# A change to a kernel

A Trainium2 kernel in raw Bass. Each change is traced through the code before it is run; then its result is given, and at the end why.

## The inputs

From the reference program:

~~~python
kernel_name = 'mk_conv_attn_hybrid_d2_conv_nhwc128_r4_824e5c'
~~~

The reference program's inputs, by name, type and shape:

~~~text
x: float32 [16, 16, 16, 32]
L0_conv_w_qkv: float32 [32, 384]
L0_conv_w_out: float32 [128, 32]
L0_conv_b_out: float32 [32]
L0_conv_g_ln: float32 [32]
L0_conv_b_ln: float32 [32]
L1_attn_Wq: float32 [32, 32]
L1_attn_Wk: float32 [32, 32]
L1_attn_Wv: float32 [32, 32]
L1_ffn_W: float32 [32, 32]
L1_ffn_V: float32 [32, 32]
L1_ffn_gamma: float32 [32]
L1_ffn_beta: float32 [32]
~~~

## The kernel

This version passes the check below. Parts that the changes do not touch are left out, as marked.

~~~python
from contextlib import ExitStack
import numpy as np
import concourse.bass as bass
from concourse import mybir
ALU = mybir.AluOpType
ACT = mybir.ActivationFunctionType
F32 = mybir.dt.float32
BF16 = mybir.dt.bfloat16
I32 = mybir.dt.int32
AX_X = mybir.AxisListType.X
P = 128
def conv_attn_rnn(nc, x, w_qkv, w_out, b_out, g_ln, b_ln, w_q, w_k, w_v, w_ffn, v_ffn, gamma, beta, out):
    B, HH, WW, C = x.shape
    T = HH * WW
    G = P // C
    R = B // G
    HALVES = T // P
    HEADS = w_out.shape[0] // C
    TW = HALVES * P
    TB = G * HALVES
    ATTN_SCALE = float(C) ** -0.5
    MASKED = -1e30
    EPS = 1e-5
    assert (P, G, R, HALVES, HEADS) == (128, 4, 4, 2, 4)
    STRIDE = 4
    CHUNKS = T // STRIDE
    WARM = 12
    LEAD = -(-WARM // STRIDE)
    STEPS = WARM + STRIDE
    CHAINS = 2
    RPC = R // CHAINS
    KEEP = {"inputs": 6, "input 1": 1, "input 2": 2, "value weights": 2,
            "queries 0": 2, "queries 1": 1, "keys 0": 2, "keys 1": 1,
            "projection 1": 3, "weights 0": 3, "turn 2": 3, "projection 2": 2,
            "second turns": 15, "second turn": 3, "batch statistics": 4, "scan": 9}
    AGREE = 2.0 ** -20
    with ExitStack() as ctx:
        def sb(name, shape, dt=F32):
            return ctx.enter_context(nc.sbuf_tensor(name, shape, dt))
        def sem(name):
            return ctx.enter_context(nc.semaphore(name))
        bank = [ctx.enter_context(nc.psum_tensor(f"bank{i}", [P, 512], F32)) for i in range(8)]
        x_tok = sb("x_tok", [P, HALVES, R, G, C])
        wqk4 = sb("wqk4", [P, 2 * P])
# ... lines 45 to 59 left out
        small_bd = sb("small_bd", [P, 5, G, C])
        wvT_bd = sb("wvT_bd", [P, P])
        wT_bd = sb("wT_bd", [P, P])
        vT_bd = sb("vT_bd", [P, P])
        score_bd = sb("score_bd", [P, P])
        table_in = sb("table_in", [P, 1])
        idle_b = sb("idle_b", [P, 512], BF16)
        ident = sb("ident", [P, P])
        ident_b = sb("ident_b", [P, P], BF16)
        rep_id = sb("rep_id", [C, G, C])
        negid_b = sb("negid_b", [P, P], BF16)
        blockmask = sb("blockmask", [P, HEADS, C])
        groupavg = sb("groupavg", [P, G, C])
        ones_f = sb("ones_f", [P, 1])
        halfneg = sb("halfneg", [P, 8])
        sel32 = sb("sel32", [P, 8, P], BF16)
        sel4 = sb("sel4", [P, G, P], BF16)
        sel8 = sb("sel8", [P, 8, P], BF16)
        mask_ts = sb("mask_ts", [P, P], BF16)
# ... lines 79 to 91 left out
        eqk = sb("eqk", [P, R, G, 512])
# ... lines 93 to 117 left out
        psum_r = sb("psum_r", [P, R, G * HALVES])
        attn = sb("attn", [P, R, G * HALVES, C])
        t2 = sb("t2", [P, R, G * HALVES, C])
        tn2T = sb("tn2T", [P, R, TW])
        wxT = sb("wxT", [P, R, TW])
        bn_stats = sb("bn_stats", [P, R, 6])
        bn_mv = sb("bn_mv", [P, 2])
        bn_sc = sb("bn_sc", [P, 8])
        wxn = sb("wxn", [P, STRIDE, R, CHUNKS])
        ys = sb("ys", [P, R, CHUNKS, STRIDE])
        warm = sb("warm", [P, WARM, R, CHUNKS])
        out_tok = sb("out_tok", [P, R, G, HALVES, C])
        diff = sb("diff", [P, R, CHUNKS - 1])
        worst = sb("worst", [P, 2])
        again = sb("again", [1, 1], I32)
        state = sb("state", [P, R, STRIDE])
        s_x = [sem(f"s_x{r}") for r in range(R)]
        s_wraw = sem("s_wraw")
        s_wsmall = sem("s_wsmall")
        s_rep = sem("s_rep")
        s_wqk4 = sem("s_wqk4")
# ... lines 139 to 173 left out
        s_sqin = [sem(f"s_sqin{n}") for n in range(3)]
# ... lines 175 to 195 left out
        s_attn = sem("s_attn")
# ... lines 197 to 201 left out
        s_bnin = sem("s_bnin")
        s_bnsc = sem("s_bnsc")
        s_bnp = sem("s_bnp")
        s_bnve = sem("s_bnve")
        s_bnrs = sem("s_bnrs")
        s_wxn = sem("s_wxn")
        s_pre = [sem(f"s_pre{c}") for c in range(CHAINS)]
        s_y = [sem(f"s_y{c}") for c in range(CHAINS)]
        s_yT = sem("s_yT")
        s_fin = sem("s_fin")
        s_stored = sem("s_stored")
        s_worst = sem("s_worst")
        s_votes = sem("s_votes")
        s_flag = sem("s_flag")
        s_mm = sem("s_mm")
        s_state = sem("s_state")
        s_kept = sem("s_kept")
        def place(s):
            at = (s - WARM) // STRIDE
            return (s - WARM) % STRIDE, at, max(0, -at)
        def step_by_step(engine):
            engine.wait_ge(s_flag, 1)
            return engine.If(engine.value_load(again[0:1, 0:1], min_val=0, max_val=P) > 0)
        xbank = [bank[4], bank[5], bank[6], bank[5]]
        assert R == 4
        tbank = [bank[4], bank[5], bank[5], bank[5]]
        vbank = [bank[7], bank[7], bank[7], bank[5]]
        wbank = [bank[4], bank[4], bank[4], bank[7]]
        def neg_banks(r):
            return (bank[7], bank[7]) if r == 0 else (bank[5], bank[5])
        block = ctx.enter_context(nc.Block())
        @block.sync
        def _(sp):
            def load(r):
                for h in range(HALVES):
                    sp.dma_start(x_tok[:, h, r],
                                 x.rearrange("b (h q) w c -> h (q w) b c", h=HALVES)[h, :, G * r:G * (r + 1)])\
                        .then_inc(s_x[r], 16)
            load(0)
            sp.dma_start(w_raw[:, 0:3 * P], w_qkv).then_inc(s_wraw, 16)
            load(1)
            load(2)
            sp.dma_start(wout_sb[:], w_out).then_inc(s_wout, 16)
            sp.dma_start(brow[C:C + 1, :], b_out.rearrange("(a c) -> a c", a=1)).then_inc(s_wout, 16)
            load(3)
            sp.dma_start(gln_bc[:], g_ln.partition_broadcast(P)).then_inc(s_lnp, 16)
            sp.dma_start(bln_bc[:], b_ln.partition_broadcast(P)).then_inc(s_lnp, 16)
            for n, w in enumerate((w_q, w_k, w_v, w_ffn, v_ffn)):
                sp.dma_start(w_raw[:, 3 * P + n * C:3 * P + (n + 1) * C], w).then_inc(s_wsmall, 16)
            for n, w in enumerate((gamma, beta)):
                at = 3 * P + 5 * C + n
                sp.dma_start(w_raw[:, at:at + 1], w.rearrange("(c a) -> c a", a=1)).then_inc(s_wsmall, 16)
            def store(time):
                for r in range(R):
                    sp.wait_ge(s_fin, time * R + r + 1)
                    sp.dma_start(out.rearrange("b (h q) w c -> (q w) (b h) c", h=HALVES)[:, TB * r:TB * (r + 1)],
                                 out_tok[:, r].rearrange("p g h c -> p (g h) c")).then_inc(s_stored, 16)
            store(0)
            with step_by_step(sp):
                store(1)
                sp.wait_ge(s_stored, 2 * 16 * R)
            sp.wait_ge(s_stored, 16 * R)
        @block.gpsimd
        def _(pool):
            count = [0]
            def link(ins):
                count[0] += 1
                ins.then_inc(s_pool, 1)
                pool.wait_ge(s_pool, count[0])
            def select(t, op, fill, base, pattern, mult=1):
                return pool.affine_select(out=t, in_=t, compare_op=op, fill=fill, base=base,
                                          pattern=pattern, channel_multiplier=mult)
            link(pool.memset(ident[:], 0.0))
            select(ident[:], ALU.not_equal, 1.0, 0, [[-1, P]]).then_inc(s_ident, 1)
            link(pool.memset(rep_id[:], 0.0))
            select(rep_id[:], ALU.not_equal, 1.0, 0, [[0, G], [-1, C]]).then_inc(s_ident, 1)
            link(pool.memset(halfneg[:], -0.5))
            link(pool.memset(sel32[:], 0.0))
            def gn(r):
                pool.wait_ge(s_gnve, r + 1)
                pool.tensor_tensor(gn_rs[:, r:r + 1], gn_ve[:, r:r + 1], halfneg[:, 0:1], ALU.pow).then_inc(s_gnrs, 1)
            def gn_cast(r):
                pool.wait_ge(s_xnT, r + 1)
                pool.tensor_copy(xnT_b[:, r], xnT[:, r]).then_inc(s_xnTb, 1)
# ... lines 286 to 288 left out
            link(pool.memset(sel4[:], 0.0))
            select(sel4[:], ALU.not_equal, 1.0, 0, [[-1, G], [0, P]]).then_inc(s_const, 1)
            gn(2)
            gn_cast(1)
            link(pool.memset(blockmask[:], 1.0))
            link(select(blockmask[:], ALU.is_ge, 0.0, 0, [[-C, HEADS], [0, C]]))
            select(blockmask[:], ALU.is_ge, 0.0, C - 1, [[C, HEADS], [0, C]], -1).then_inc(s_const, 1)
            gn(3)
            gn_cast(2)
            gn_cast(3)
            pool.wait_ge(s_lnp, 32)
            for r in range(R):
                pool.wait_ge(s_x[r], 16 * HALVES)
                pool.tensor_tensor(xb[:, r].rearrange("p (h g) c -> p h g c", h=HALVES), x_tok[:, :, r],
                                   bln_bc[:, None, None, :].broadcast_to([P, HALVES, G, C]), ALU.add).then_inc(s_xb, 1)
            link(pool.memset(sel8[:], 0.0))
            link(select(sel8[:], ALU.not_equal, 1.0, 0, [[-1, 8], [0, P]]))
            link(pool.memset(mask_ts[:], 0.0))
            link(select(mask_ts[:], ALU.is_ge, MASKED, 0, [[-1, P]]))
            link(pool.memset(mask_st[:], 0.0))
            link(select(mask_st[:], ALU.is_ge, MASKED, 0, [[1, P]], -1))
            link(pool.memset(groupavg[:], 0.0))
            for g in range(G - 1):
                link(select(groupavg[:], ALU.not_equal, 1.0 / G, -C * g, [[0, G], [-1, C]]))
            select(groupavg[:], ALU.not_equal, 1.0 / G, -C * (G - 1), [[0, G], [-1, C]]).then_inc(s_const, 1)
            def heads(r):
                pool.wait_ge(s_z4, G * (r + 1))
                link(pool.tensor_tensor(z4[:, r, :, 0:2 * C], z4[:, r, :, 0:2 * C], z4[:, r, :, 2 * C:4 * C], ALU.add))
                pool.tensor_tensor(z[:, r], z4[:, r, :, 0:C], z4[:, r, :, C:2 * C], ALU.add).then_inc(s_z, 1)
                pool.wait_ge(s_z, r + 1)
                link(pool.tensor_tensor(zg[:, r], z[:, r], gln_bc[:, None, :].broadcast_to([P, 8, C]), ALU.mult))
            def power(n, r):
                pool.wait_ge(s_ve[n], r + 1)
                pool.tensor_tensor(ln_rs[:, n, r], ln_ve[:, n, r], halfneg[:], ALU.pow).then_inc(s_rs[n], 1)
                if n == 0:
                    pool.wait_ge(s_rs[0], r + 1)
                    link(pool.tensor_tensor(zg[:, r], zg[:, r],
                                            ln_rs[:, 0, r][:, :, None].broadcast_to([P, G * HALVES, C]), ALU.mult))
                    pool.tensor_tensor(t1[:, r], zg[:, r], xb[:, r], ALU.add).then_inc(s_t1, 1)
            heads(0)
            pool.wait_ge(s_xb, R)
# ... lines 330 to 336 left out
            heads(3)
            power(1, 2)
            power(0, 3)
            power(1, 3)
            for r in range(2):
                power(2, r)
            pool.wait_ge(s_bnve, 1)
            pool.tensor_tensor(bn_sc[:, 1:2], bn_sc[:, 0:1], halfneg[:, 0:1], ALU.pow).then_inc(s_bnrs, 1)
            pool.memset(state[:, :, 0:STRIDE - 1], 0.0).then_inc(s_kept, 1)
            with step_by_step(pool):
                with pool.Fori(0, CHUNKS) as j:
                    pool.wait_ge(s_state, (j + 1) * STRIDE + 1)
                    pool.tensor_copy(ys[:, :, bass.ds(j, 1), :], state[:, :, None, :]).then_inc(s_kept, 1)
        @block.scalar
        def _(act):
            def evac(dst, src, ready, n, done):
                act.wait_ge(ready, n)
                act.copy(dst, src).then_inc(done, 1)
            evac(wqk4[:], bank[0][:, 0:2 * P], s_rep, 1, s_wqk4)
            def xn1_out(r):
                evac(xn1[:, r, :, :, 0:C], xbank[r][:, 0:256].rearrange("p (h g c) -> p h g c", h=2, g=G),
                     s_xnk, r + 1, s_xn1)
            def exp_a(r):
                for g in range(G):
                    act.wait_ge(s_qk, r * G + g + 1)
                    act.activation(eqk[:, r, g], bank[g][:], ACT.Exp).then_inc(s_expA, 1)
            def square(n, src, r):
                act.wait_ge(s_sqin[n], r + 1)
                act.activation(sq[:, n % 2, r], src[:, r], ACT.Square).then_inc(s_sq[n], 1)
            def square_z(r):
                act.wait_ge(s_z, r + 1)
                act.activation(sq[:, 0, r], z[:, r], ACT.Square).then_inc(s_sq[0], 1)
            def gram_out(r):
                evac(gram[:, r], bank[4][0:C + 1, :], s_gram, r + 1, s_gramS)
            def turned(r):
                evac(tnT[:, r], tbank[r][:, 0:TW], s_T, r + 1, s_tnT)
                evac(tnT_b[:, r], tbank[r][:, 0:TW], s_T, r + 1, s_tnTb)
            def projected(r):
                evac(uT_b[:, r], bank[6][:, 0:TW], s_u, r + 1, s_uTb)
                evac(uT[:, r], bank[6][:, 0:TW], s_u, r + 1, s_uT)
                evac(v1[:, r, :, :, 0:C], bank[6][:, 256:512].rearrange("p (h g c) -> p h g c", h=2, g=G),
                     s_u, r + 1, s_v1)
            def values_out(r):
                evac(pvT[:, r], vbank[r][:].rearrange("p (b t) -> p b t", b=2), s_pv, 2 * (r + 1), s_pvT)
            def exp_b(r):
                for g in range(G):
                    act.wait_ge(s_st, r * G + g + 1)
                    act.activation(probsT[:, r, g], bank[g][:, 0:3 * P], ACT.Exp).then_inc(s_expB, 1)
            def turned_2(r):
                evac(tn2T[:, r], wbank[r][:, 0:TW], s_T2, r + 1, s_tn2T)
            def ffn_out(r):
                if r == R - 1:
                    act.wait_ge(s_bnst, R)
                evac(wxT[:, r], wbank[r][:, 0:TW], s_wx, r + 1, s_wxS)
            def deviation(r):
                act.wait_ge(s_ve[2], r + 1)
                act.activation(ln_sd[:, r], ln_ve[:, 2, r], ACT.Sqrt).then_inc(s_sd, 1)
            def square_1(r):
                square(1, tc[:, 0], r)
            def square_2(r):
                square(2, tc[:, 1], r)
# ... lines 398 to 443 left out
            turned_2(2)
            ffn_out(2)
            turned_2(3)
            ffn_out(3)
            act.activation(table_in[:], halfneg[:, 0:1], ACT.Sigmoid)
            for s in range(STEPS):
                m, at, j0 = place(s)
                for c in range(CHAINS):
                    rr = slice(c * RPC, (c + 1) * RPC)
                    dst = warm[:, s, rr, j0:] if s < WARM else ys[:, rr, :, s - WARM]
                    if s == 0:
                        if c == 0:
                            act.wait_ge(s_rows, 2)
                        act.wait_ge(s_bnsc, 1)
                        act.wait_ge(s_wxS, R)
                        act.activation(dst, wxT[:, rr].rearrange("p r (j m) -> p m r j", m=STRIDE)[:, m, :, 0:CHUNKS - j0],
                                       ACT.Sigmoid, bias=bn_sc[:, 6:7], scale=bn_sc[:, 4:5]).then_inc(s_y[c], 1)
                        continue
                    else:
                        act.wait_ge(s_pre[c], s)
                        src = bank[2 * c + s % 2][:, 0:RPC * CHUNKS].rearrange("p (r j) -> p r j", r=RPC)[:, :, j0:]
                    act.activation(dst, src, ACT.Sigmoid).then_inc(s_y[c], 1)
            with step_by_step(act):
                with act.Fori(0, CHUNKS) as j:
                    act.wait_ge(s_kept, j + 1)
                    for m in range(STRIDE):
                        act.wait_ge(s_mm, j * STRIDE + (m + 1))
                        act.activation(state[:, :, m], bank[m % 4][:, 0:R], ACT.Sigmoid).then_inc(s_state, 1)
        @block.vector
        def _(dve):
            count = [0]
            def link(ins):
                count[0] += 1
                ins.then_inc(s_dve, 1)
                dve.wait_ge(s_dve, count[0])
# ... lines 479 to 489 left out
            def gn_stats_of(r):
                dve.wait_ge(s_xT, r + 1)
                link(dve.bn_stats(gn_stats[:, r], xbank[r][:, 0:TW]))
                link(dve.bn_aggr(gn_mv[:, r], gn_stats[:, r]))
                dve.tensor_scalar(gn_ve[:, r:r + 1], gn_mv[:, r, 1:2], EPS, None, ALU.add).then_inc(s_gnve, 1)
            def gn_apply(r):
                dve.wait_ge(s_gnrs, r + 1)
                dve.tensor_scalar(xnT[:, r], xbank[r][:, 0:TW], gn_mv[:, r, 0:1], gn_rs[:, r:r + 1],
                                  ALU.subtract, ALU.mult).then_inc(s_xnT, 1)
            def weights_1():
                dve.wait_ge(s_const, 2)
# ... lines 501 to 507 left out
                dve.tensor_tensor(wout_bd[:], wout_c[:, None, :].broadcast_to([P, HEADS, C]), blockmask[:],
                                  ALU.mult).then_inc(s_wprep, 1)
                link(dve.tensor_reduce(bsum[C:C + 1, :], brow[C:C + 1, :], AX_X, ALU.add))
                link(dve.tensor_scalar(bsum[C:C + 1, :], bsum[C:C + 1, :], 1.0 / C, None, ALU.mult))
                dve.tensor_scalar(proj[C:C + 1, 0:C], brow[C:C + 1, :], bsum[C:C + 1, 0:1], None, ALU.subtract)
                dve.memset(proj[C:C + 1, P:P + 1], 1.0)
            def weights_2():
                dve.wait_ge(s_wpe, 1)
                dve.tensor_copy(wv_t[:], bank[7][:, 0:C]).then_inc(s_wev, 1)
            def weights_3():
                dve.wait_ge(s_wpe, 2)
                dve.tensor_copy(proj[0:C, 0:P], bank[7][0:C, 0:P]).then_inc(s_wev, 1)
            def weights_4():
                dve.wait_ge(s_small4, 1)
                dve.tensor_tensor(small_bd[:], small4[:, 0:5 * C].rearrange("p (n c) -> p n c", n=5)[:, :, None, :]
                                  .broadcast_to([P, 5, G, C]), blockmask[:, None].broadcast_to([P, 5, G, C]),
                                  ALU.mult).then_inc(s_wprep, 1)
            def weights_5():
                dve.wait_ge(s_wpe, 3)
                dve.tensor_scalar(score_bd[:], bank[7][:, 0:P], ATTN_SCALE, None, ALU.mult)
                dve.tensor_copy(wvT_bd[:], bank[7][:, P:2 * P])
                dve.tensor_copy(wT_bd[:], bank[7][:, 2 * P:3 * P])
                dve.tensor_copy(vT_bd[:], bank[7][:, 3 * P:4 * P]).then_inc(s_wev, 1)
                dve.memset(v1[:, :, :, :, C + 1:], 0.0)
                dve.memset(v1[:, :, :, :, C:C + 1], 1.0)
                dve.memset(warm[:, :, :, 0:LEAD], 0.0).then_inc(s_rows, 1)
            def max_a(r):
                for g in range(G):
                    dve.wait_ge(s_maxA, r * G + g + 1)
                    dve.tensor_reduce(qmax_b[:, r, :, g, :],
                                      bank[g][:, 0:256].rearrange("p (h e d) -> p h e d", h=2, d=C), AX_X, ALU.max)
                    dve.tensor_reduce(kmax_b[:, r, g:g + 1], bank[g][:, 256:512], AX_X, ALU.max).then_inc(s_redA, 1)
            def shift_a(r):
                dve.wait_ge(s_negA, r + 1)
                dve.tensor_copy(qshift[0:32, r], neg_banks(r)[0][0:32, 384:])
                dve.tensor_copy(kshift[0:G, r], neg_banks(r)[1][0:G, 256:384]).then_inc(s_shA, 1)
            def contexts(r):
                m = [bank[5 + half][:, 0:272].rearrange("p (g n) -> p g n", g=2) for half in range(2)]
                for half in range(2):
                    dve.wait_ge(s_ctx, 2 * r + half + 1)
                    ins = dve.reciprocal(ksum_r[:, r, 2 * half:2 * half + 2], m[half][:, :, P])
                link(ins)
# ... lines 550 to 555 left out
            def heads(r, gs):
                for g in gs:
                    dve.wait_ge(s_out, r * G + g + 1)
                    o = bank[(7, 4)[g % 2]][:, 0:264].rearrange("p (h n) -> p h n", h=2)
                    rq = qsum_r[:, r, g].rearrange("p (h e) -> p h e", h=2)
                    link(dve.reciprocal(rq, o[:, :, P:P + HEADS]))
                    dve.tensor_tensor(z4[:, r].rearrange("p (h g) (e c) -> p g h e c", h=2, e=HEADS)[:, g],
                                      o[:, :, 0:P].rearrange("p h (e c) -> p h e c", e=HEADS),
                                      rq[:, :, :, None].broadcast_to([P, 2, HEADS, C]), ALU.mult).then_inc(s_z4, 1)
            def bc(t):
                return t[:, :, None].broadcast_to([P, G * HALVES, C])
            def variance(n, r):
                dve.wait_ge(s_sq[n], r + 1)
                link(dve.tensor_reduce(ln_sum[:, n, r], sq[:, n % 2, r], AX_X, ALU.add))
                dve.tensor_scalar(ln_ve[:, n, r], ln_sum[:, n, r], 1.0 / C, EPS, ALU.mult, ALU.add).then_inc(s_ve[n], 1)
            def center(n, src, r):
                link(dve.tensor_reduce(ln_mean[:, n, r], src[:, r], AX_X, ALU.add))
                link(dve.tensor_scalar(ln_mean[:, n, r], ln_mean[:, n, r], 1.0 / C, None, ALU.mult))
                dve.tensor_tensor(tc[:, n - 1, r], src[:, r], bc(ln_mean[:, n, r]), ALU.subtract).then_inc(s_sqin[n], 1)
            def normalize(n, r):
                if n == 2 and r >= 2:
                    dve.wait_ge(s_sd, r - 1)
                    link(dve.reciprocal(ln_rs[:, n, r], ln_sd[:, r]))
                else:
                    dve.wait_ge(s_rs[n], r + 1)
                dve.tensor_tensor(tn[:, n - 1, r].rearrange("p h g c -> p (h g) c"), tc[:, n - 1, r],
                                  bc(ln_rs[:, n, r]), ALU.mult).then_inc(s_tn[n - 1], 1)
            def gain(r):
                dve.wait_ge(s_t1, r + 1)
                center(1, t1, r)
            def max_b(r):
                for g in range(G):
                    dve.wait_ge(s_maxB, r * G + g + 1)
                    dve.tensor_reduce(smax_b[:, r, 0, g:g + 1], bank[g][:, 0:P], AX_X, ALU.max)
                    dve.tensor_reduce(smax_b[:, r, 1, g:g + 1], bank[g][:, P:3 * P], AX_X, ALU.max).then_inc(s_redB, 1)
            def shift_b(r):
                dve.wait_ge(s_negB, r + 1)
                dve.tensor_copy(sshift[0:8, r], bank[5][0:8, 0:P]).then_inc(s_shB, 1)
            def attend(r):
                dve.wait_ge(s_pvk, r + 1)
                pv = vbank[r][:].rearrange("p (k n) -> p k n", n=2 * C)
                link(dve.reciprocal(psum_r[:, r], pv[:, :, C]))
                dve.tensor_tensor(attn[:, r], pv[:, :, 0:C], bc(psum_r[:, r]), ALU.mult).then_inc(s_attn, 1)
            def add_attention(r):
                dve.wait_ge(s_attn, r + 1)
                link(dve.tensor_tensor(t2[:, r], attn[:, r], t1[:, r], ALU.add))
                center(2, t2, r)
            def wx_stats(r):
                dve.wait_ge(s_wx if r == R - 1 else s_wxS, r + 1)
                dve.bn_stats(bn_stats[:, r], wbank[r][:, 0:TW] if r == R - 1 else wxT[:, r]).then_inc(s_bnst, 1)
            gn_stats_of(0)
            dve.wait_ge(s_wqk4, 1)
# ... lines 608 to 688 left out
            wx_stats(1)
            normalize(2, 3)
            wx_stats(2)
            wx_stats(3)
            dve.wait_ge(s_bnst, R)
            link(dve.bn_aggr(bn_mv[:], bn_stats[:].rearrange("p r n -> p (r n)")))
            dve.scalar_tensor_tensor(out=bn_mv[:, 1:2], in0=bn_mv[:, 0:1], scalar=bn_mv[:, 0:1], in1=bn_mv[:, 1:2],
                                     op0=ALU.mult, op1=ALU.add).then_inc(s_bnin, 1)
            dve.wait_ge(s_bnp, 1)
            dve.tensor_scalar(bn_sc[:, 2:3], bank[6][:, 0:1], -1.0, None, ALU.mult)
            link(dve.tensor_scalar(bn_sc[:, 3:4], bank[6][:, 1:2], EPS, None, ALU.add))
            dve.scalar_tensor_tensor(out=bn_sc[:, 0:1], in0=bank[6][:, 0:1], scalar=bn_sc[:, 2:3],
                                     in1=bn_sc[:, 3:4], op0=ALU.mult, op1=ALU.add).then_inc(s_bnve, 1)
            dve.wait_ge(s_bnrs, 1)
            link(dve.tensor_tensor(bn_sc[:, 4:5], bn_sc[:, 1:2], gam4, ALU.mult))
            dve.scalar_tensor_tensor(out=bn_sc[:, 6:7], in0=bn_sc[:, 4:5], scalar=bn_sc[:, 2:3], in1=bet4,
                                     op0=ALU.mult, op1=ALU.add).then_inc(s_bnsc, 1)
            dve.wait_ge(s_bnsc, 1)
            dve.wait_ge(s_wxS, R)
            for s in range(1, STRIDE + 1):
                m = place(s)[0]
                dve.tensor_scalar(wxn[:, m], wxT[:].rearrange("p r (j m) -> p m r j", m=STRIDE)[:, m],
                                  bn_sc[:, 4:5], bn_sc[:, 6:7], ALU.mult, ALU.add).then_inc(s_wxn, 1)
            def residual(time):
                for r in range(R):
                    dve.wait_ge(s_yT, time * R + r + 1)
                    dve.tensor_tensor(
                        out_tok[:, r].rearrange("p g h c -> p h g c"),
                        bank[4 + r][:, 0:TW].rearrange("p (h g c) -> p h g c", h=HALVES, g=G),
                        t2[:, r].rearrange("p (h g) c -> p h g c", h=HALVES), ALU.add).then_inc(s_fin, 1)
            dve.memset(state[:, :, STRIDE - 1:], 0.0).then_inc(s_state, 1)
            residual(0)
            link(dve.tensor_tensor(diff[:], warm[:, WARM - 1, :, 1:], ys[:, :, 0:CHUNKS - 1, STRIDE - 1], ALU.subtract))
            link(dve.tensor_tensor(diff[:], diff[:], diff[:], ALU.mult))
            link(dve.tensor_reduce(worst[:, 0:1], diff[:].rearrange("p r j -> p (r j)"), AX_X, ALU.max))
            dve.tensor_scalar(worst[:, 1:2], worst[:, 0:1], AGREE ** 2, None, ALU.is_gt).then_inc(s_worst, 1)
            dve.wait_ge(s_votes, 1)
            dve.tensor_copy(again[:], bank[0][0:1, 0:1]).then_inc(s_flag, 1)
            with step_by_step(dve):
                dve.wait_ge(s_stored, 16 * R)
                residual(1)
        @block.tensor
        def _(pe):
            def rows(t, g):
                return t[C * g:C * (g + 1)]
            def keep_awake(place_of_wait, at=7):
                for _ in range(KEEP[place_of_wait]):
                    pe.matmul(bank[at][:], idle_b[:, 0:P], idle_b[:], start=True, stop=True)
            rep = rep_id[:].rearrange("p g c -> p (g c)")
            def x_in(r):
                pe.wait_ge(s_x[r], 16 * HALVES)
                if r == 3:
                    pe.wait_ge(s_xn1, 2)
                for h in range(HALVES):
                    ins = pe.transpose(xbank[r][:, h * P:(h + 1) * P], x_tok[:, h, r].rearrange("p g c -> p (g c)"),
                                       ident[:])
                ins.then_inc(s_xT, 1)
            def x_back(r):
                pe.wait_ge(s_xnT, r + 1)
                for h in range(HALVES):
                    ins = pe.transpose(xbank[r][:, h * P:(h + 1) * P], xnT[:, r, h * P:(h + 1) * P], ident[:])
                ins.then_inc(s_xnk, 1)
            def value_weights():
                pe.transpose(bank[7][:, 0:C], w_raw[:, 2 * P:3 * P], ident[0:C, 0:C]).then_inc(s_wpe, 1)
            def projection():
                pe.wait_ge(s_wev, 1)
                pe.wait_ge(s_wprep, 1)
                pe.matmul(bank[7][0:C, 0:P], wv_t[:], wout_bd[:].rearrange("p h c -> p (h c)"),
                          start=True, stop=True).then_inc(s_wpe, 1)
            def small_rows():
                pe.wait_ge(s_wsmall, 16 * 7)
                pe.wait_ge(s_wev, 2)
                pe.matmul(bank[7][:, 0:5 * C + 2], rep, w_raw[:, 3 * P:], start=True, stop=True).then_inc(s_rep, 1)
            def small_blocks():
                pe.wait_ge(s_wprep, 2)
                bd = [small_bd[:, n].rearrange("p g c -> p (g c)") for n in range(5)]
                pe.matmul(bank[7][:, 0:P], bd[0], bd[1], start=True, stop=True)
                for n in range(3):
                    ins = pe.transpose(bank[7][:, (n + 1) * P:(n + 2) * P], bd[2 + n], ident[:])
                ins.then_inc(s_wpe, 1)
            def max_a(r):
# ... lines 770 to 778 left out
                for g in range(G):
                    pe.matmul(bank[g][:, 256:512], rows(wqk4_b, g)[:, P:2 * P], rows(xnT_b, g)[:, r, :],
                              start=True, stop=True).then_inc(s_maxA, 1)
            def neg_a(r):
                if r == 0:
                    pe.wait_ge(s_wev, 1)
                if r == 1:
                    pe.wait_ge(s_xn1, R)
                pe.wait_ge(s_redA, G * (r + 1))
                pe.matmul(neg_banks(r)[0][0:32, 384:], qmax_b[:, r].rearrange("p h g e -> p (h g e)"), negid_b[:],
                          start=True, stop=True)
                pe.matmul(neg_banks(r)[1][0:G, 256:384], kmax_b[:, r], negid_b[:], start=True, stop=True).then_inc(s_negA, 1)
            def queries(r):
                for g in range(G):
                    if r == 0 and g % 2 == 0:
                        pe.wait_ge(s_xn1, 1)
                        keep_awake("queries 0", at=4)
                    if r == 1 and g % 2 == 0:
                        pe.wait_ge(s_xn1, 3)
                        keep_awake("queries 1", at=6)
                    pe.wait_ge(s_redA, r * G + g + 1)
                    pe.matmul(bank[g][:, 0:256], rows(wqk4, g)[:, 0:P], rows(xnT, g)[:, r, :],
                              start=True, stop=True)
            def keys(r, h):
                if r + h <= 1:
                    keep_awake(f"keys {r}", at=(4, 6)[r])
                for g in range(G):
                    pe.matmul(bank[g][:, 256 + h * P:256 + (h + 1) * P], rows(xnT, g)[:, r, h * P:(h + 1) * P],
                              rows(wqk4, g)[:, P:2 * P], start=False, stop=True, skip_group_check=True)
# ... lines 808 to 832 left out
            def contexts(r):
                pe.wait_ge(s_gramS, r + 1)
                if r == 0:
                    pe.wait_ge(s_wev, 2)
                for g in range(G):
                    ins = pe.matmul(bank[5 + g // 2][:, 136 * (g % 2):136 * (g % 2) + P + 1],
                                    gram[:, r, g * P:(g + 1) * P], proj[:], start=True, stop=True)
                    if g % 2:
                        ins.then_inc(s_ctx, 1)
            def outs(r, gs):
                if r == 0 and gs and gs[0] == 0:
                    pe.wait_ge(s_wev, 3)
                for g in gs:
# ... lines 846 to 853 left out
                    ins.then_inc(s_out, 1)
            def turn(r):
                if r == 0:
                    pe.wait_ge(s_z4, 2 * G)
# ... lines 858 to 897 left out
            def neg_b(r):
                pe.wait_ge(s_redB, G * (r + 1))
                if r:
                    pe.wait_ge(s_tnTb, r + 1)
                pe.matmul(bank[5][0:8, 0:P], smax_b[:, r].rearrange("p h g -> p (h g)"), negid_b[:],
                          start=True, stop=True).then_inc(s_negB, 1)
            def scores(r, ks):
                if ks == 0:
                    pe.wait_ge(s_uT, r + 1)
                for g in range(G):
                    pe.wait_ge(s_redB, r * G + g + 1)
                    pe.matmul(bank[g][:, 256 * ks:256 * ks + TW - ks * P], rows(tnT, g)[:, r, ks * P:(ks + 1) * P],
                              rows(uT, g)[:, r, ks * P:TW], start=(ks == 0), stop=True,
                              skip_group_check=(ks == 1))
            def masks(r):
                for g in range(G):
                    for ks in range(HALVES):
                        pe.matmul(bank[g][:, 256 * ks:256 * ks + P], ident_b[:], mask_st[:],
                                  start=False, stop=True, skip_group_check=True)
            def shifts_b(r):
                pe.wait_ge(s_shB, r + 1)
                for g in range(G):
                    for ks in range(HALVES):
                        for qs in range(ks, HALVES):
                            at = 256 * ks + (qs - ks) * P
                            ins = pe.matmul(bank[g][:, at:at + P], sel8[:, qs * G + g, :], sshift[:, r],
                                            start=False, stop=True, skip_group_check=True)
                    ins.then_inc(s_st, 1)
            def values(r, b):
                if r == 0:
                    pe.wait_ge(s_z4, G * R)
                elif r < 3:
                    pe.wait_ge(s_attn, r)
                else:
                    pe.wait_ge(s_shB, R)
# ... lines 933 to 940 left out
            def values_back(r):
                pe.wait_ge(s_pvT, r + 1)
                for h in range(HALVES):
                    for b in range(2):
                        ins = pe.transpose(vbank[r][:, (2 * h + b) * P:(2 * h + b + 1) * P],
                                           pvT[:, r, b, h * P:(h + 1) * P], ident[:])
                ins.then_inc(s_pvk, 1)
            def turn_2(r):
                pe.wait_ge(s_tn[1], r + 1)
                if r == 3:
                    pe.wait_ge(s_attn, 3)
                elif r:
                    pe.wait_ge(s_wxS, r)
                for h in range(HALVES):
                    ins = pe.transpose(wbank[r][:, h * P:(h + 1) * P], tn[:, 1, r, h].rearrange("p g c -> p (g c)"),
                                       ident[:])
                ins.then_inc(s_T2, 1)
            def ffn(r):
                pe.wait_ge(s_tn2T, r + 1)
                pe.matmul(wbank[r][:, 0:TW], wT_bd[:], tn2T[:, r], start=True, stop=True).then_inc(s_wx, 1)
            pe.wait_ge(s_idle, 1)
            keep_awake("inputs")
            pe.wait_ge(s_ident, 2)
            x_in(0)
            pe.wait_ge(s_wraw, 16)
            pe.matmul(bank[0][:, 0:2 * P], rep, w_raw[:, 0:2 * P], start=True, stop=True).then_inc(s_rep, 1)
            x_in(1)
            keep_awake("input 1")
# ... lines 969 to 1022 left out
            for r in range(R):
# ... lines 1024 to 1050 left out
                if r + 1 < R:
# ... lines 1052 to 1056 left out
                        keep_awake("turn 2", at=7)
                    if r + 2 < R:
                        turn(r + 2)
                    masks(r + 1)
                    shifts_b(r + 1)
            values(3, 1)
            turn_2(1)
            values_back(3)
            ffn(1)
            keep_awake("second turns", at=3)
            for r in range(2, R):
                turn_2(r)
                keep_awake("second turn", at=3)
                ffn(r)
            keep_awake("batch statistics", at=3)
            pe.wait_ge(s_bnin, 1)
            pe.matmul(bank[6][:, 0:2], groupavg[:].rearrange("p g c -> p (g c)"), bn_mv[:],
                      start=True, stop=True).then_inc(s_bnp, 1)
            keep_awake("scan", at=3)
            def part(c, s):
                return bank[2 * c + s % 2][:, 0:RPC * CHUNKS].rearrange("p (r j) -> p r j", r=RPC)
            def inputs(c, s):
                m, at, j0 = place(s)
                if s >= 3:
                    pe.wait_ge(s_y[c], s - 1)
                if s <= STRIDE:
                    pe.wait_ge(s_wxn, s)
                pe.matmul(part(c, s)[:, :, j0:], ident[:], wxn[:, m, c * RPC:(c + 1) * RPC, j0 + at:CHUNKS + at],
                          start=True, stop=False)
            for c in range(CHAINS):
                inputs(c, 1)
            for s in range(1, STEPS):
                j0 = place(s)[2]
                for c in range(CHAINS):
                    rr = slice(c * RPC, (c + 1) * RPC)
                    src = warm[:, s - 1, rr, j0:] if s <= WARM else ys[:, rr, :, s - 1 - WARM]
                    pe.wait_ge(s_y[c], s)
                    pe.matmul(part(c, s)[:, :, j0:], vT_bd[:], src, start=False, stop=True).then_inc(s_pre[c], 1)
                    if s + 1 < STEPS:
                        inputs(c, s + 1)
            def back(time):
                for r in range(R):
                    if time:
                        pe.wait_ge(s_fin, R)
                    else:
                        pe.wait_ge(s_y[r // RPC], STEPS)
                    for h in range(HALVES):
                        js = slice(h * CHUNKS // 2, (h + 1) * CHUNKS // 2)
                        ins = pe.transpose(bank[4 + r][:, h * P:(h + 1) * P],
                                           ys[:, r, js].rearrange("p j m -> p (j m)"), ident[:])
                    ins.then_inc(s_yT, 1)
            back(0)
            pe.wait_ge(s_worst, 1)
            pe.matmul(bank[0][0:1, 0:1], worst[:, 1:2], ones_f[:], start=True, stop=True).then_inc(s_votes, 1)
            with step_by_step(pe):
                with pe.Fori(0, CHUNKS) as j:
                    for m in range(STRIDE):
                        pe.matmul(bank[m % 4][:, 0:R], ident[:], wxn[:, m, :, bass.ds(j, 1)], start=True, stop=False)
                        pe.wait_ge(s_state, j * STRIDE + (m + 1))
                        pe.matmul(bank[m % 4][:, 0:R], vT_bd[:], state[:, :, (m + STRIDE - 1) % STRIDE],
                                  start=False, stop=True).then_inc(s_mm, 1)
                pe.wait_ge(s_kept, CHUNKS + 1)
                back(1)
_INS = ["x", "L0_conv_w_qkv", "L0_conv_w_out", "L0_conv_b_out", "L0_conv_g_ln", "L0_conv_b_ln", "L1_attn_Wq",
        "L1_attn_Wk", "L1_attn_Wv", "L1_ffn_W", "L1_ffn_V", "L1_ffn_gamma", "L1_ffn_beta"]
def kernel(**inputs):
# ... lines 1123 to 1126 left out
    for name in _INS:
        a = np.ascontiguousarray(inputs[name])
        arrays[f"in_{name}_dram"] = a
        args.append(nc.dram_tensor(f"in_{name}_dram", a.shape, mybir.dt.from_np(a.dtype), kind="ExternalInput").ap())
    shape = np.asarray(inputs["x"]).shape
    args.append(nc.dram_tensor("out_0_dram", shape, F32, kind="ExternalOutput").ap())
# ... lines 1133 to 1136 left out
~~~

## The check

Each version is built for the chip and then run in the instruction-level simulator with its race detector on. The run must end, and the outputs must be finite and agree with the reference within bounds. A version can fail by a data race, a semaphore race, a deadlock, NaN or inf, wrong values, a read of memory that it has not written, or a refusal by the build. The simulator fills memory that was never written with NaN and refuses most reads of bytes that still belong to an earlier tile.

## Change 1, to the kernel above

~~~diff
--- before.py
+++ after.py
@@ -32,7 +32,7 @@
     KEEP = {"inputs": 6, "input 1": 1, "input 2": 2, "value weights": 2,
             "queries 0": 2, "queries 1": 1, "keys 0": 2, "keys 1": 1,
             "projection 1": 3, "weights 0": 3, "turn 2": 3, "projection 2": 2,
-            "second turns": 15, "second turn": 3, "batch statistics": 4, "scan": 9}
+            "second turns": 2, "second turn": 1, "batch statistics": 1, "scan": 2}
     AGREE = 2.0 ** -20
     with ExitStack() as ctx:
         def sb(name, shape, dt=F32):
@@ -66,6 +66,7 @@
         idle_b = sb("idle_b", [P, 512], BF16)
         ident = sb("ident", [P, P])
         ident_b = sb("ident_b", [P, P], BF16)
+        perm = sb("perm", [P, STRIDE, P // STRIDE])
         rep_id = sb("rep_id", [C, G, C])
         negid_b = sb("negid_b", [P, P], BF16)
         blockmask = sb("blockmask", [P, HEADS, C])
@@ -124,9 +125,10 @@
         bn_mv = sb("bn_mv", [P, 2])
         bn_sc = sb("bn_sc", [P, 8])
         wxn = sb("wxn", [P, STRIDE, R, CHUNKS])
-        ys = sb("ys", [P, R, CHUNKS, STRIDE])
-        warm = sb("warm", [P, WARM, R, CHUNKS])
-        out_tok = sb("out_tok", [P, R, G, HALVES, C])
+        ys = sb("ys", [P, STRIDE, R, CHUNKS])
+        warm = sb("warm", [P, WARM, R, CHUNKS + LEAD])
+        resid = eqk[:, 0, 0:CHAINS, :].rearrange("p n (m g c) -> p n m g c", m=STRIDE, g=G)
+        out_tok = sb("out_tok", [P, CHAINS, G, STRIDE, C])
         diff = sb("diff", [P, R, CHUNKS - 1])
         worst = sb("worst", [P, 2])
         again = sb("again", [1, 1], I32)
@@ -208,6 +210,8 @@
         s_pre = [sem(f"s_pre{c}") for c in range(CHAINS)]
         s_y = [sem(f"s_y{c}") for c in range(CHAINS)]
         s_yT = sem("s_yT")
+        s_res = sem("s_res")
+        s_diff = sem("s_diff")
         s_fin = sem("s_fin")
         s_stored = sem("s_stored")
         s_worst = sem("s_worst")
@@ -227,6 +231,9 @@
         tbank = [bank[4], bank[5], bank[5], bank[5]]
         vbank = [bank[7], bank[7], bank[7], bank[5]]
         wbank = [bank[4], bank[4], bank[4], bank[7]]
+        rbank = [bank[6], bank[5]]
+        ybank = [bank[4], bank[7]]
+        zbank = [bank[0], bank[2]]
         def neg_banks(r):
             return (bank[7], bank[7]) if r == 0 else (bank[5], bank[5])
         block = ctx.enter_context(nc.Block())
@@ -252,10 +259,13 @@
                 at = 3 * P + 5 * C + n
                 sp.dma_start(w_raw[:, at:at + 1], w.rearrange("(c a) -> c a", a=1)).then_inc(s_wsmall, 16)
             def store(time):
-                for r in range(R):
-                    sp.wait_ge(s_fin, time * R + r + 1)
-                    sp.dma_start(out.rearrange("b (h q) w c -> (q w) (b h) c", h=HALVES)[:, TB * r:TB * (r + 1)],
-                                 out_tok[:, r].rearrange("p g h c -> p (g h) c")).then_inc(s_stored, 16)
+                for c in range(CHAINS):
+                    sp.wait_ge(s_fin, time * CHAINS + c + 1)
+                    for half in range(RPC):
+                        r = c * RPC + half
+                        sp.dma_start(out.rearrange("b q (j m) c -> (q j) b (m c)", m=STRIDE)[:, G * r:G * (r + 1)],
+                                     out_tok[half * CHUNKS:(half + 1) * CHUNKS, c].rearrange("p g m c -> p g (m c)"))\
+                            .then_inc(s_stored, 16)
             store(0)
             with step_by_step(sp):
                 store(1)
@@ -301,6 +311,8 @@
                 pool.wait_ge(s_x[r], 16 * HALVES)
                 pool.tensor_tensor(xb[:, r].rearrange("p (h g) c -> p h g c", h=HALVES), x_tok[:, :, r],
                                    bln_bc[:, None, None, :].broadcast_to([P, HALVES, G, C]), ALU.add).then_inc(s_xb, 1)
+            link(pool.memset(perm[:], 0.0))
+            link(select(perm[:], ALU.not_equal, 1.0, 0, [[-1, STRIDE], [-STRIDE, P // STRIDE]]))
             link(pool.memset(sel8[:], 0.0))
             link(select(sel8[:], ALU.not_equal, 1.0, 0, [[-1, 8], [0, P]]))
             link(pool.memset(mask_ts[:], 0.0))
@@ -343,10 +355,16 @@
             pool.wait_ge(s_bnve, 1)
             pool.tensor_tensor(bn_sc[:, 1:2], bn_sc[:, 0:1], halfneg[:, 0:1], ALU.pow).then_inc(s_bnrs, 1)
             pool.memset(state[:, :, 0:STRIDE - 1], 0.0).then_inc(s_kept, 1)
+            for c in range(CHAINS):
+                rr = slice(c * RPC, (c + 1) * RPC)
+                pool.wait_ge(s_y[c], STEPS)
+                pool.tensor_tensor(diff[:, rr], warm[:, WARM - 1, rr, 1:CHUNKS], ys[:, STRIDE - 1, rr, 0:CHUNKS - 1],
+                                   ALU.subtract).then_inc(s_diff, 1)
             with step_by_step(pool):
                 with pool.Fori(0, CHUNKS) as j:
                     pool.wait_ge(s_state, (j + 1) * STRIDE + 1)
-                    pool.tensor_copy(ys[:, :, bass.ds(j, 1), :], state[:, :, None, :]).then_inc(s_kept, 1)
+                    pool.tensor_copy(ys[:, :, :, bass.ds(j, 1)],
+                                     state[:].rearrange("p r m -> p m r")[:, :, :, None]).then_inc(s_kept, 1)
         @block.scalar
         def _(act):
             def evac(dst, src, ready, n, done):
@@ -450,13 +468,14 @@
                 m, at, j0 = place(s)
                 for c in range(CHAINS):
                     rr = slice(c * RPC, (c + 1) * RPC)
-                    dst = warm[:, s, rr, j0:] if s < WARM else ys[:, rr, :, s - WARM]
+                    dst = warm[:, s, rr, j0:CHUNKS] if s < WARM else ys[:, s - WARM, rr, :]
                     if s == 0:
                         if c == 0:
                             act.wait_ge(s_rows, 2)
                         act.wait_ge(s_bnsc, 1)
                         act.wait_ge(s_wxS, R)
-                        act.activation(dst, wxT[:, rr].rearrange("p r (j m) -> p m r j", m=STRIDE)[:, m, :, 0:CHUNKS - j0],
+                        act.activation(warm[:, 0, rr, j0:j0 + CHUNKS].rearrange("p r (h j) -> p r h j", h=HALVES),
+                                       wxT[:, rr].rearrange("p r (h m j) -> p m r h j", h=HALVES, m=STRIDE)[:, m],
                                        ACT.Sigmoid, bias=bn_sc[:, 6:7], scale=bn_sc[:, 4:5]).then_inc(s_y[c], 1)
                         continue
                     else:
@@ -695,9 +714,9 @@
             dve.scalar_tensor_tensor(out=bn_mv[:, 1:2], in0=bn_mv[:, 0:1], scalar=bn_mv[:, 0:1], in1=bn_mv[:, 1:2],
                                      op0=ALU.mult, op1=ALU.add).then_inc(s_bnin, 1)
             dve.wait_ge(s_bnp, 1)
-            dve.tensor_scalar(bn_sc[:, 2:3], bank[6][:, 0:1], -1.0, None, ALU.mult)
-            link(dve.tensor_scalar(bn_sc[:, 3:4], bank[6][:, 1:2], EPS, None, ALU.add))
-            dve.scalar_tensor_tensor(out=bn_sc[:, 0:1], in0=bank[6][:, 0:1], scalar=bn_sc[:, 2:3],
+            dve.tensor_scalar(bn_sc[:, 2:3], bank[4][:, 0:1], -1.0, None, ALU.mult)
+            link(dve.tensor_scalar(bn_sc[:, 3:4], bank[4][:, 1:2], EPS, None, ALU.add))
+            dve.scalar_tensor_tensor(out=bn_sc[:, 0:1], in0=bank[4][:, 0:1], scalar=bn_sc[:, 2:3],
                                      in1=bn_sc[:, 3:4], op0=ALU.mult, op1=ALU.add).then_inc(s_bnve, 1)
             dve.wait_ge(s_bnrs, 1)
             link(dve.tensor_tensor(bn_sc[:, 4:5], bn_sc[:, 1:2], gam4, ALU.mult))
@@ -707,26 +726,34 @@
             dve.wait_ge(s_wxS, R)
             for s in range(1, STRIDE + 1):
                 m = place(s)[0]
-                dve.tensor_scalar(wxn[:, m], wxT[:].rearrange("p r (j m) -> p m r j", m=STRIDE)[:, m],
+                dve.tensor_scalar(wxn[:, m].rearrange("p r (h j) -> p r h j", h=HALVES),
+                                  wxT[:].rearrange("p r (h m j) -> p m r h j", h=HALVES, m=STRIDE)[:, m],
                                   bn_sc[:, 4:5], bn_sc[:, 6:7], ALU.mult, ALU.add).then_inc(s_wxn, 1)
-            def residual(time):
-                for r in range(R):
-                    dve.wait_ge(s_yT, time * R + r + 1)
-                    dve.tensor_tensor(
-                        out_tok[:, r].rearrange("p g h c -> p h g c"),
-                        bank[4 + r][:, 0:TW].rearrange("p (h g c) -> p h g c", h=HALVES, g=G),
-                        t2[:, r].rearrange("p (h g) c -> p h g c", h=HALVES), ALU.add).then_inc(s_fin, 1)
+            for c in range(CHAINS):
+                dve.wait_ge(s_res, RPC * (c + 1))
+                link(dve.tensor_copy(resid[:, c].rearrange("p m g c -> p (m g c)"), rbank[c][:]))
+            def residual(time, c, ms, at):
+                dve.wait_ge(s_yT, 2 * CHAINS * time + at)
+                yt = ybank[c] if ms.start == 0 else zbank[c]
+                return dve.tensor_tensor(out_tok[:, c, :, ms].rearrange("p g m c -> p m g c"),
+                                         yt[:, ms.start * P:ms.stop * P].rearrange("p (m g c) -> p m g c", g=G, c=C),
+                                         resid[:, c, ms], ALU.add)
+            def residuals(time):
+                for c in range(CHAINS):
+                    residual(time, c, slice(0, STRIDE - 1), c + 1)
+                for c in range(CHAINS):
+                    residual(time, c, slice(STRIDE - 1, STRIDE), CHAINS + c + 1).then_inc(s_fin, 1)
             dve.memset(state[:, :, STRIDE - 1:], 0.0).then_inc(s_state, 1)
-            residual(0)
-            link(dve.tensor_tensor(diff[:], warm[:, WARM - 1, :, 1:], ys[:, :, 0:CHUNKS - 1, STRIDE - 1], ALU.subtract))
+            residuals(0)
+            dve.wait_ge(s_diff, CHAINS)
             link(dve.tensor_tensor(diff[:], diff[:], diff[:], ALU.mult))
             link(dve.tensor_reduce(worst[:, 0:1], diff[:].rearrange("p r j -> p (r j)"), AX_X, ALU.max))
             dve.tensor_scalar(worst[:, 1:2], worst[:, 0:1], AGREE ** 2, None, ALU.is_gt).then_inc(s_worst, 1)
             dve.wait_ge(s_votes, 1)
-            dve.tensor_copy(again[:], bank[0][0:1, 0:1]).then_inc(s_flag, 1)
+            dve.tensor_copy(again[:], bank[1][0:1, 0:1]).then_inc(s_flag, 1)
             with step_by_step(dve):
                 dve.wait_ge(s_stored, 16 * R)
-                residual(1)
+                residuals(1)
         @block.tensor
         def _(pe):
             def rows(t, g):
@@ -953,8 +980,16 @@
                     pe.wait_ge(s_wxS, r)
                 for h in range(HALVES):
                     ins = pe.transpose(wbank[r][:, h * P:(h + 1) * P], tn[:, 1, r, h].rearrange("p g c -> p (g c)"),
-                                       ident[:])
+                                       perm[:].rearrange("p m j -> p (m j)"))
                 ins.then_inc(s_T2, 1)
+            def rest(r):
+                pe.wait_ge(s_sqin[2], r + 1)
+                for m in range(STRIDE):
+                    for h in range(HALVES):
+                        at = (r % RPC) * CHUNKS + h * (CHUNKS // 2)
+                        ins = pe.matmul(rbank[r // RPC][at:at + CHUNKS // 2, m * P:(m + 1) * P], perm[:, m, :],
+                                        t2[:, r, h * G:(h + 1) * G].rearrange("p g c -> p (g c)"), start=True, stop=True)
+                ins.then_inc(s_res, 1)
             def ffn(r):
                 pe.wait_ge(s_tn2T, r + 1)
                 pe.matmul(wbank[r][:, 0:TW], wT_bd[:], tn2T[:, r], start=True, stop=True).then_inc(s_wx, 1)
@@ -1063,15 +1098,22 @@
             turn_2(1)
             values_back(3)
             ffn(1)
+            rest(0)
+            rest(1)
             keep_awake("second turns", at=3)
-            for r in range(2, R):
-                turn_2(r)
-                keep_awake("second turn", at=3)
-                ffn(r)
+            turn_2(2)
+            keep_awake("second turn", at=3)
+            ffn(2)
+            pe.wait_ge(s_attn, R)
+            rest(2)
+            turn_2(3)
+            keep_awake("second turn", at=3)
+            ffn(3)
             keep_awake("batch statistics", at=3)
             pe.wait_ge(s_bnin, 1)
-            pe.matmul(bank[6][:, 0:2], groupavg[:].rearrange("p g c -> p (g c)"), bn_mv[:],
+            pe.matmul(bank[4][:, 0:2], groupavg[:].rearrange("p g c -> p (g c)"), bn_mv[:],
                       start=True, stop=True).then_inc(s_bnp, 1)
+            rest(3)
             keep_awake("scan", at=3)
             def part(c, s):
                 return bank[2 * c + s % 2][:, 0:RPC * CHUNKS].rearrange("p (r j) -> p r j", r=RPC)
@@ -1083,31 +1125,41 @@
                     pe.wait_ge(s_wxn, s)
                 pe.matmul(part(c, s)[:, :, j0:], ident[:], wxn[:, m, c * RPC:(c + 1) * RPC, j0 + at:CHUNKS + at],
                           start=True, stop=False)
+            def back_of(c, m, to):
+                return pe.transpose(to[:, m * P:(m + 1) * P],
+                                    ys[:, m, c * RPC:(c + 1) * RPC].rearrange("p r j -> p (r j)"), ident[:])
+            def early_back(c, time):
+                if time:
+                    pe.wait_ge(s_fin, CHAINS)
+                else:
+                    pe.wait_ge(s_y[c], STEPS - 1)
+                for m in range(STRIDE - 1):
+                    ins = back_of(c, m, ybank[c])
+                ins.then_inc(s_yT, 1)
+            def back(time):
+                if time:
+                    for c in range(CHAINS):
+                        early_back(c, time)
+                for c in range(CHAINS):
+                    if not time:
+                        pe.wait_ge(s_y[c], STEPS)
+                    back_of(c, STRIDE - 1, zbank[c]).then_inc(s_yT, 1)
             for c in range(CHAINS):
                 inputs(c, 1)
             for s in range(1, STEPS):
                 j0 = place(s)[2]
                 for c in range(CHAINS):
                     rr = slice(c * RPC, (c + 1) * RPC)
-                    src = warm[:, s - 1, rr, j0:] if s <= WARM else ys[:, rr, :, s - 1 - WARM]
+                    src = warm[:, s - 1, rr, j0:CHUNKS] if s <= WARM else ys[:, s - 1 - WARM, rr, :]
                     pe.wait_ge(s_y[c], s)
                     pe.matmul(part(c, s)[:, :, j0:], vT_bd[:], src, start=False, stop=True).then_inc(s_pre[c], 1)
                     if s + 1 < STEPS:
                         inputs(c, s + 1)
-            def back(time):
-                for r in range(R):
-                    if time:
-                        pe.wait_ge(s_fin, R)
                     else:
-                        pe.wait_ge(s_y[r // RPC], STEPS)
-                    for h in range(HALVES):
-                        js = slice(h * CHUNKS // 2, (h + 1) * CHUNKS // 2)
-                        ins = pe.transpose(bank[4 + r][:, h * P:(h + 1) * P],
-                                           ys[:, r, js].rearrange("p j m -> p (j m)"), ident[:])
-                    ins.then_inc(s_yT, 1)
+                        early_back(c, 0)
             back(0)
             pe.wait_ge(s_worst, 1)
-            pe.matmul(bank[0][0:1, 0:1], worst[:, 1:2], ones_f[:], start=True, stop=True).then_inc(s_votes, 1)
+            pe.matmul(bank[1][0:1, 0:1], worst[:, 1:2], ones_f[:], start=True, stop=True).then_inc(s_votes, 1)
             with step_by_step(pe):
                 with pe.Fori(0, CHUNKS) as j:
                     for m in range(STRIDE):
~~~

### Trace

Step 1, the hunks in order.
- `KEEP`: smaller counts at four places.
- New `perm` [128,4,32].
- `ys` becomes [P,STRIDE,R,CHUNKS]; `warm` has 67 columns; `resid` is a view of `eqk`; `out_tok` is [P,2,4,4,32].
- New `s_res`, `s_diff`; new `rbank` (6,5), `ybank` (4,7), `zbank` (0,2).
- SP: `store` waits on `s_fin` by chain, two DMAs each.
- Pool: builds `perm`; computes `diff` per chain; the loop copy is reindexed.
- ACT: step 0 and `dst` reindexed.
- DVE: batch statistics read bank 4; `wxn` reindexed; `resid` copies; `residuals`; `again` reads bank 1.
- PE: `turn_2` uses `perm`; `rest(r)` added; bnp goes to bank 4; `early_back`/`back`; vote goes to bank 1.

Step 2, what `perm` holds. Pattern `[[-1, STRIDE], [-STRIDE, P // STRIDE]]` with multiplier 1 gives p - m - 4j. Where it is zero the fill 1.0 lands, so perm[4j+m, m, j] = 1. Flattened it is a 128x128 permutation. A transpose is `in.T @ identity`, the form in which the Trainium skill states it for TensorE, so wbank column h*128 + m*32 + j receives token h*128 + 4j + m. The operand is fp32 like `ident`. Whether the builder insists on a true identity is not shown; the stated product supports a permutation.

Step 3, is `perm` complete before PE reads it? Both Pool instructions are `link`ed, so Pool waits for each. `turn_2(0)` waits `s_tn[1] >= 1`; that comes from `normalize(2, 0)`, which waits `s_rs[2]`, incremented by `power(2, 0)` later on Pool. The chain covers `rest` too, since `rest(0)` follows `turn_2(1)` on PE.

Step 4, token order downstream. `ffn` keeps columns. `wxn[:, m]` as [r,h,j] takes `(h m j)`, so wxn[m, r, h*32+j] is token h*128+4j+m = 4*(32h+j)+m. Chunk and phase agree. `bn_stats` does not depend on order. Each operand has three free dims.

Step 5, scan indices.
- s=0: place gives m=0, at=-3, j0=3. The write is `warm[:, 0, rr, 3:67]`, 64 columns as [2,2,32]; the source is [2,2,32]. Column 67 is the bound. Columns 64 to 66 are never read.
- s=1: j0=3, `wxn` 0:61, src `warm[:,0,rr,3:64]`, 61 each.
- s=4: j0=2, src `warm[:,3,rr,2:64]`; column 2 comes from the memset of 0:LEAD, covered by `s_rows >= 2`.
- s=12: j0=0, src `warm[:,11,rr,0:64]`, dst `ys[:,0,rr,:]`.
- s=15: src `ys[:,2,rr,:]`, dst `ys[:,3,rr,:]`.

All read cells are written.

Step 6, `rest`. lhsT is [128,32], rhs is [128,128], output 32 partitions at 0, 32, 64 or 96, columns m*128. These are legal column tiles and each output stays in one bank. Every matmul has start=True, which clears bits but no data, and nothing accumulates there later. The result on partition (r%2)*64 + 32h + j, columns (m,g,c), is t2 of token 4*chunk+m. Two rests fill all 128 partitions and 512 columns. t2 is complete: `add_attention` links its write, then `center` increments `s_sqin[2]`.

Step 7, could `rest(0)` overwrite bank 6 while ACT still reads it in `projected`? The last read is the v1 evacuation of r=3, signalled by `s_v1`. `values` is partly left out, so its wait is not visible; v1 is an operand that PE must have ordered before `values(3, 1)`, which precedes `rest(0)`. No printed line shows a gap. The DVE reads in `contexts` belong to an earlier phase, ahead of the last three projections.

Step 8, bank 5. `rest(2)` follows `pe.wait_ge(s_attn, R)`, and `attend(3)` is the last DVE reader of vbank[3]=bank 5. `values_back(3)` already waited for the ACT read through `s_pvT`. Is there a cycle? `attend(3)` needs `values_back(3)`, issued before; the DVE tail reaches `wx_stats(2)` only after `normalize(2,3)`. `turn_2(3)` needed attention 3 before as well, so nothing waits backwards.

Step 9, bnp in bank 4. Its last readers are ACT's `ffn_out` 0 to 2. `s_bnin` follows `wx_stats(2)`, which waits `s_wxS >= 3`. Meanwhile `ffn_out(3)` reads bank 7. That closes it. `rest(3)` then writes bank 5, apart from the DVE reads of bank 4.

Step 10, `resid` in `eqk[:, 0, 0:2]`. Old readers on PE fed `s_out`, the gram path to `s_ctx` and, for `probsT`, a view of `eqk` read by `values`, through `values_back` to `s_pvk`, all waited by DVE long before. The copies wait `s_res` 2 and 4; four rests increment it before the scan. Each copy is linked. Nothing else rewrites eqk, so the second pass can reuse it.

Step 11, output transposes. The surviving `else:` pairs with `if s + 1 < STEPS`, so at s=15 each chain calls `early_back(c, 0)`. It waits `s_y[c] >= 15`, steps 0..14, hence ys phases 0 to 2. It writes banks 4 and 7 columns 0:384. Bank 4's bnp reads precede `s_bnsc`, which gates the scan; bank 7's ACT read precedes `s_wxS >= 4`, and its DVE read precedes `s_bnin`. Phase 3 waits 16 and goes to banks 0 and 2, columns 384:512. ACT's s=14 reads of banks 0/2 are finished, and s=15 uses banks 1/3.

Step 12, counts. `s_yT` is 1, 2 (early) and 3, 4 (late); DVE waits 1, 2, 3, 4, and 5 to 8 on the second pass. While DVE reads bank 4, PE writes 7; while DVE reads 0, PE writes 2. The vote waits `s_worst`, after `s_diff >= 2`, hence both s_y at 16, so bank 1 is free. `s_fin` gets 1, 2, then 3, 4; `store` waits exactly those. VectorE is FIFO, so the phase 0..2 addition precedes the signalled one.

Step 13, `store`. `(q j)` has strides 512 and 128 with j=4, so it merges into 64 rows; `(m c)` is 128 contiguous. Row q*4+j is the chunk, and batches 4r..4r+3 match the loads. Both DMA sides are [64,4,128]. Four DMAs give 64 = 16*R, so the later waits of 64 and 128 hold.

Step 14, Pool `diff`: each operand is [128,2,63], in SBUF, after `s_y[c] >= 16`. DVE's squaring waits `s_diff`. In the fallback, Pool overwrites `ys` only after `s_flag`, past the vote and so past `back(0)`. Its copy is [128,4,4,1] on both sides. `back(1)` waits `s_kept` 65, hence ACT's last bank reads, and `s_fin >= 2`.

Step 15, space: perm +512 B and warm +576 B, other sizes equal; small. The reduced `KEEP` matmuls carry no data, and bank 3 still has the same predecessors.

Step 16, weighing. No fault was found. The riskiest new access is `rest` writing banks 6 and 5: bank 5 is closed by `pe.wait_ge(s_attn, R)`, bank 6 rests on v1's ordering in left-out lines. The permutation inside `pe.transpose` is the second risk. The forecast is a pass.

Verdict before the run: it passes the check (chance of passing: 86 in 100).

### Result

The version passed the check.

## Why change 1 passed

A near version failed with a data race:

~~~text
RaceCondition: Single-core race (core 0)
READ(eqk) without proper synchronization with prior op WRITE(eqk) which is DVE instruction #267, but this READ is only synchronized with DVE instructions through #266.
Prior Instruction I-1054 : DVE TensorCopy wait:S[s_res]>=2 out=[dt.float32@eqk_set:[[8192, 128], [1, 512]]] in=[dt.float32@bank6_set:[[512, 128], [1, 512]]] 
Current Instruction I-1059 : DVE TensorTensor wait:S[s_yT]>=1 out=[dt.float32@out_tok_set:[[1024, 128], [32, 3], [128, 4], [1, 32]]] in=[dt.float32@bank4_set:[[512, 128], [1, 384]], dt.float32@eqk_set:[[8192, 128], [1, 384]]] op=AluOpType.add 
Prior Instruction Traceback:
  File
~~~

From that version to this one:

~~~diff
--- before.py
+++ after.py
@@ -732,5 +732,5 @@
             for c in range(CHAINS):
                 dve.wait_ge(s_res, RPC * (c + 1))
-                dve.tensor_copy(resid[:, c].rearrange("p m g c -> p (m g c)"), rbank[c][:])
+                link(dve.tensor_copy(resid[:, c].rearrange("p m g c -> p (m g c)"), rbank[c][:]))
             def residual(time, c, ms, at):
                 dve.wait_ge(s_yT, 2 * CHAINS * time + at)
~~~

The easiest place to break is the read of `resid` by the first `residual`. DVE writes `resid`, a view of `eqk`, with `tensor_copy`, and later DVE additions take `resid[:, c, ms]` as their second input. For two such DVE instructions, the order on one engine does not count as ordering for the checker.

`link(dve.tensor_copy(resid[:, c]...` increments `s_dve` on completion and makes DVE wait for it, for each chain, before `residuals(0)`.

The near version has the bare `dve.tensor_copy`. Its message names exactly that pair: the TensorCopy I-1054, from bank6 into eqk, and the TensorTensor I-1059, which reads bank4 and eqk. I-1059 waits only for `s_yT`, which follows PE transposes of `ys`. The read is ordered only "through #266", one short of the copy #267. Instruction #266 is likely the last `wxn` operation, which PE awaits through `s_wxn`.

That this same-engine read on DVE is not ordered by queue order alone comes from the message. The Trainium skill also says that DRAIN does not make such a read safe, but its measurements lose the hazard with one intervening DVE operation. Here the second copy and the `state` memset stand between, so harm to this pair on a chip is unclear and not run.

The trace in hindsight. The forecast was right. Step 10 holds the deciding fact, "Each copy is linked", but does not ask what breaks without the link, and step 16 ranks other accesses as riskier. Recounted: `s_yT` reaches 4 per pass, `s_kept` 65, `perm` adds 512 B and `warm` 576 B. Step 7 rested on left-out lines of `values` and `projected`'s ordering, and step 2 guessed that a permutation is accepted in `pe.transpose`; the simulator pass settles both for the checker only. The `step_by_step` second pass may not have been taken in the run, so steps 12 and 14 on it stay open.

To carry over. When a change stages data in SBUF for a later instruction on the same Vector queue, check that a completion wait on the staging copy, or on a later compute instruction of that queue (as the linked `bn_sc[:, 3:4]` operation covers the bare `bn_sc[:, 2:3]` one), or an explicit drain, stands before the first read. A wait on another engine's semaphore covers the copy only if that engine's chain itself waited for the copy's completion or for that of a later compute instruction of the same queue.
